# A change to a kernel

A Trainium2 kernel in Tile. Each change is traced through the code before it is run; then its result is given, and at the end why.

## The kernel

This version passes the check below.

~~~python
from contextlib import ExitStack
import concourse.bass as bass
import concourse.tile as tile
from concourse import mybir
from concourse.masks import make_identity
from concourse._compat import with_exitstack
F32 = mybir.dt.float32
I32 = mybir.dt.int32
AF = mybir.ActivationFunctionType
ALU = mybir.AluOpType
AX = mybir.AxisListType
@with_exitstack
def recurrent_moe_kernel(
    ctx: ExitStack,
    tc: tile.TileContext,
    x: bass.AP,
    W_in: bass.AP,
    b_in: bass.AP,
    W_g: bass.AP,
    b_g: bass.AP,
    W_out: bass.AP,
    b_out: bass.AP,
    wg: bass.AP,
    w1: bass.AP,
    w2: bass.AP,
    w3: bass.AP,
    sw1: bass.AP,
    sw2: bass.AP,
    sw3: bass.AP,
    out: bass.AP,
):
    nc = tc.nc
    P = 128
    B, S, D = x.shape
    N = B * S
    SD = W_g.shape[1]
    E = wg.shape[0]
    H = w1.shape[2]
    K = 4
    G = 8
    EG = E // G
    LG = 4
    EPS = 1e-5
    CAP = max(1, int(1.25 * N * K / E))
    SLOTS = E * CAP
    NJ = N // P
    CT = 4
    CW = CT * P
    NC = N // CW
    RT = 8
    NR = NJ // RT
    KD = D // P
    KH = H // P
    XR = D + E + 1
    TR = RT * P
    EJ = CAP // P
    FIRST = (E + 1) * P
    FM = 72
    FS, FG = 32, 64
    BIG = 1.0e30
    GONE = -3.0e38
    x_f = x.rearrange("b s d -> (b s) d")
    out_f = out.rearrange("b s d -> (b s) d")
    PSUM = bass.MemoryType.PSUM
    dram = ctx.enter_context(tc.tile_pool(name="dram", bufs=1, space=bass.MemoryType.DRAM))
    keep = ctx.enter_context(tc.tile_pool(name="keep", bufs=1))
    wpool = ctx.enter_context(tc.tile_pool(name="wpool", bufs=2))
    ps_tp = ctx.enter_context(tc.tile_pool(name="ps_tp", bufs=2, space=PSUM))
    ps_mm = ctx.enter_context(tc.tile_pool(name="ps_mm", bufs=4, space=PSUM))
    ps_o = ctx.enter_context(tc.tile_pool(name="ps_o", bufs=2, space=PSUM))
    xd_d = dram.tile([FIRST + SLOTS, XR], F32, name="xd_d")
    y_d = dram.tile([N + CAP, D], F32, name="y_d")
    ident = keep.tile([P, P], F32, name="ident")
    make_identity(nc, ident)
    used = keep.tile([P, E, EJ], I32, name="used")
    start = keep.tile([1, E, EJ], I32, name="start")
    dump = keep.tile([P, EJ], F32, name="dump")
    s_all = keep.tile([P, NJ, D], F32, name="s_all")
    def mm(ps, pairs):
        for i, (lhsT, rhs) in enumerate(pairs):
            nc.tensor.matmul(ps, lhsT, rhs, start=(i == 0), stop=(i == len(pairs) - 1))
    def apart(key, ins):
        tc.declare_no_dep(ins.ins, group=key, reason="different rows")
        tc.add_to_no_dep_group(key, ins.ins)
    def chunk(rows, c):
        r, h = divmod(c, RT // CT)
        return rows[r * TR : (r + 1) * TR, :].rearrange("(p j) d -> p j d", j=RT)[:, h * CT : (h + 1) * CT, :]
    def load_expert(e):
        w = wpool.tile([P, 3, KD, H], F32, tag="w", name=f"w_{e}")
        for i, src in enumerate((w1, w3, w2)):
            nc.sync.dma_start(out=w[:, i], in_=src[e].rearrange("(k p) h -> p k h", p=P))
        return w
    def glu_hidden(pool, w_a, w_b, xT, n, name):
        hT = pool.tile([P, KH, CW], F32, tag="hT", name=f"hT_{name}")
        for m in range(KH):
            cols = slice(m * P, (m + 1) * P)
            pa = ps_mm.tile([P, CW], F32, tag="mm", name=f"pa_{name}_{m}")
            mm(pa[:, :n], [(w_a[:, k, cols], xT[:, k, :n]) for k in range(KD)])
            pb = ps_mm.tile([P, CW], F32, tag="mm", name=f"pb_{name}_{m}")
            mm(pb[:, :n], [(w_b[:, k, cols], xT[:, k, :n]) for k in range(KD)])
            a = pool.tile([P, CW], F32, tag="silu", name=f"a_{name}_{m}")
            nc.scalar.activation(a[:, :n], pa[:, :n], AF.Silu)
            nc.vector.tensor_tensor(hT[:, m, :n], a[:, :n], pb[:, :n], ALU.mult)
        return hT
    def transpose_in(src, j, p0, p1):
        for k, ps in enumerate((p0, p1)):
            nc.tensor.transpose(ps[:, j * P : (j + 1) * P], src[:, k * P : (k + 1) * P], ident)
    ET = mybir.EngineType
    engines = {ET.PE, ET.DVE, ET.Activation, ET.SP}
    with tc.tile_pool(name="ab", bufs=1) as ab, tc.tile_pool(name="xp", bufs=4) as xp, tc.tile_pool(
        name="rt", bufs=2
    ) as rt, tc.tile_pool(name="sh", bufs=2) as sh, tc.manual_schedule(engines=engines):
        xts, stats, xnT, states = {}, {}, {}, {}
        def load_x(r):
            xt = xp.tile([P, RT, XR], F32, tag="xt", name=f"xt_{r}")
            rows = x_f[r * TR : (r + 1) * TR, :].rearrange("(p j) d -> p j d", j=RT)
            for h in range(0, RT, CT):
                nc.sync.dma_start(out=xt[:, h : h + CT, 0:D], in_=rows[:, h : h + CT, :])
            xts[r] = xt
        load_x(0)
        wg_n = ab.tile([E, D], F32, name="wg_n")
        nc.scalar.dma_start(out=wg_n, in_=wg)
        Win = sh.tile([P, KH, CW], F32, tag="hT", name="Win")[:, :, 0 : D + SD]
        nc.scalar.dma_start(out=Win, in_=W_in.rearrange("(k p) c -> p k c", p=P))
        Wg_e = ab.tile([P, KD, SD], F32, name="Wg_e")
        nc.scalar.dma_start(out=Wg_e, in_=W_g[0:D, :].rearrange("(k p) c -> p k c", p=P))
        Wg_s = ab.tile([SD, SD], F32, name="Wg_s")
        nc.scalar.dma_start(out=Wg_s, in_=W_g[D : D + SD, :])
        bin_e = ab.tile([P, KD], F32, name="bin_e")
        bin_s = ab.tile([SD, 1], F32, name="bin_s")
        fb = ab.tile([P, 1], F32, name="fb")
        with nc.allow_non_contiguous_dma(reason="a bias, once"):
            nc.scalar.dma_start(out=bin_e, in_=b_in[0:D].rearrange("(k p) -> p k", p=P))
            nc.scalar.dma_start(out=bin_s, in_=b_in[D : D + SD].rearrange("(p o) -> p o", o=1))
            nc.scalar.dma_start(out=fb[FS : FS + SD, :], in_=b_in[D : D + SD].rearrange("(p o) -> p o", o=1))
            nc.scalar.dma_start(out=fb[FG : FG + SD, :], in_=b_g.rearrange("(p o) -> p o", o=1))
        load_x(1)
        sw = ab.tile([P, 3, KD, H], F32, name="sw")
        for i, src in enumerate((sw1, sw3, sw2)):
            nc.sync.dma_start(out=sw[:, i], in_=src.rearrange("(k p) h -> p k h", p=P))
        Wo_e = sh.tile([P, CT, D], F32, tag="zt", name="Wo_e")[:, 0:KD, :]
        nc.scalar.dma_start(out=Wo_e, in_=W_out[0:D, :].rearrange("(k p) c -> p k c", p=P))
        bo = ab.tile([1, D], F32, name="bo")
        nc.scalar.dma_start(out=bo, in_=b_out.rearrange("(o d) -> o d", o=1))
        Wo_s = ab.tile([SD + 1, D], F32, name="Wo_s")
        nc.scalar.dma_start(out=Wo_s[0:SD, :], in_=W_out[D : D + SD, :])
        nhalf = ab.tile([P, RT], F32, name="nhalf")
        nc.vector.memset(nhalf, -0.5)
        ones = ab.tile([P, P], F32, name="ones")
        nc.vector.memset(ones, 1.0)
        tri = ab.tile([P, P], F32, name="tri")
        nc.vector.memset(tri, 1.0)
        nc.gpsimd.affine_select(
            out=tri, in_=tri, compare_op=ALU.is_gt, fill=0.0, base=0, pattern=[[1, P]], channel_multiplier=-1
        )
        eoff = ab.tile([P, E], F32, name="eoff")
        nc.gpsimd.iota(eoff, [[CAP, E]], base=CAP + FIRST, channel_multiplier=0, allow_small_or_imprecise_dtypes=True)
        tok_f = ab.tile([P, NR, RT], F32, name="tok_f")
        nc.gpsimd.iota(
            tok_f, [[TR, NR], [1, RT]], base=0, channel_multiplier=RT, allow_small_or_imprecise_dtypes=True
        )
        at = ab.tile([P, EJ], F32, name="at")
        nc.gpsimd.iota(at, [[P, EJ]], base=0, channel_multiplier=1, allow_small_or_imprecise_dtypes=True)
        waste = ab.tile([P, E], F32, name="waste")
        nc.gpsimd.iota(waste, [[P, E]], base=0, channel_multiplier=1, allow_small_or_imprecise_dtypes=True)
        nc.vector.tensor_scalar(dump, at, float(N), None, ALU.add)
        ahead = ab.tile([1, E, EJ], F32, name="ahead")
        nc.gpsimd.iota(ahead, [[P, E * EJ]], base=P, channel_multiplier=0, allow_small_or_imprecise_dtypes=True)
        smask = ab.tile([P, E, RT], F32, name="smask")
        nc.vector.memset(smask, 1.0)
        nc.vector.memset(smask[:, :, 0:1], 0.0)
        hole = ab.tile([P, XR], F32, name="hole")
        nc.vector.memset(hole, 0.0)
        nc.scalar.dma_start(
            out=y_d[N : N + CAP, :].rearrange("(i p) d -> p i d", p=P),
            in_=hole[:, 0:D].unsqueeze(1).to_broadcast([P, EJ, D]),
        )
        nc.scalar.dma_start(out=xd_d[FIRST - P : FIRST, :], in_=hole)
        Gts, Sis = [], []
        for i in range(2):
            Gts.append(ab.tile([SD, TR], F32, name=f"Gt_{i}"))
            Sis.append(ab.tile([SD + 1, TR], F32, name=f"Si_{i}"))
            nc.gpsimd.memset(Sis[i], 1.0)
        Wf = ab.tile([P, KD, FM], F32, name="Wf")
        Wio = ab.tile([P, KD, D], F32, name="Wio")
        WiT = sh.tile([P, CT, D], F32, tag="zt", name="WiT")[:, 0:KD, :]
        WiTs = ab.tile([SD, D], F32, name="WiTs")
        def feature_weights():
            nc.vector.memset(Wf, 0.0)
            pw = ps_tp.tile([P, CW], F32, tag="tp", name="pw")
            for k in range(KD):
                nc.tensor.transpose(pw[:, k * E : (k + 1) * E], wg_n[:, k * P : (k + 1) * P], ident[:E, :E])
            nc.vector.tensor_copy(Wf[:, :, 0:E], pw[:, : KD * E].rearrange("p (k e) -> p k e", k=KD))
            nc.vector.tensor_copy(Wf[:, :, FS : FS + SD], Win[:, :, D : D + SD])
            for m in range(KD):
                pi = ps_tp.tile([P, CW], F32, tag="tp", name=f"pi_{m}")
                for k in range(KD):
                    nc.tensor.transpose(pi[:, k * P : (k + 1) * P], Win[:, k, m * P : (m + 1) * P], ident)
                nc.vector.tensor_copy(WiT[:, m, :], pi[:, 0:D])
            pi = ps_tp.tile([P, CW], F32, tag="tp", name="pi_s")
            for k in range(KD):
                nc.tensor.transpose(pi[:SD, k * P : (k + 1) * P], Win[:, k, D : D + SD], ident)
            nc.vector.tensor_copy(WiTs, pi[:SD, 0:D])
            for k in range(KD):
                ds = slice(k * P, (k + 1) * P)
                pg = ps_o.tile([P, 2, D], F32, tag="o", name=f"pwg_{k}")
                mm(
                    pg[:, 0, 0:SD],
                    [(WiT[:, m, ds], Wg_e[:, m, :]) for m in range(KD)] + [(WiTs[:, ds], Wg_s)],
                )
                nc.vector.tensor_copy(Wf[:, k, FG : FG + SD], pg[:, 0, 0:SD])
            pb_ = ps_o.tile([P, 2, D], F32, tag="o", name="pgb")
            mm(
                pb_[FG : FG + SD, 0, 0:1],
                [(Wg_e[:, m, :], bin_e[:, m : m + 1]) for m in range(KD)] + [(Wg_s, bin_s)],
            )
            nc.vector.tensor_scalar(
                fb[FG : FG + SD, :], pb_[FG : FG + SD, 0, 0:1], fb[FG : FG + SD, :], 0.5, ALU.add, ALU.mult
            )
        def out_weights():
            for k in range(KD):
                ds = slice(k * P, (k + 1) * P)
                pg = ps_o.tile([P, 2, D], F32, tag="o", name=f"pwo_{k}")
                mm(pg[:, 0, :], [(WiT[:, m, ds], Wo_e[:, m, :]) for m in range(KD)])
                nc.vector.tensor_copy(Wio[:, k, :], pg[:, 0, :])
            pb_ = ps_o.tile([P, 2, D], F32, tag="o", name="pob")
            mm(pb_[0:1, 0, :], [(bin_e[:, m : m + 1], Wo_e[:, m, :]) for m in range(KD)])
            nc.vector.tensor_tensor(bo, bo, pb_[0:1, 0, :], ALU.add)
            nc.scalar.dma_start(out=Wo_s[SD : SD + 1, :], in_=bo)
        def scale(r):
            xt = xts[r]
            st6 = xp.tile([P, RT, 6], F32, tag="st6", name=f"st6_{r}")
            mv = xp.tile([P, RT, 2], F32, tag="mv", name=f"mv_{r}")
            for j in range(RT):
                nc.vector.bn_stats(st6[:, j, :], xt[:, j, 0:D])
                nc.vector.bn_aggr(mv[:, j, :], st6[:, j, :])
            rstd = xp.tile([P, RT], F32, tag="rstd", name=f"rstd_{r}")
            nc.vector.tensor_scalar(rstd, mv[:, :, 1], EPS, None, ALU.add)
            nc.gpsimd.tensor_tensor(rstd, rstd, nhalf, ALU.pow)
            stats[r] = mv, rstd
        def norm(r):
            xt = xts[r]
            mv, rstd = stats.pop(r)
            for j in range(RT):
                nc.vector.tensor_scalar(
                    xt[:, j, 0:D], xt[:, j, 0:D], mv[:, j, 0:1], rstd[:, j : j + 1], ALU.subtract, ALU.mult
                )
        def to_features(r, h):
            xt = xts[r]
            xT = xnT[r, h] = xp.tile([P, KD, CW], F32, tag="xnT", name=f"xnT_{r}_{h}")
            p0 = ps_tp.tile([P, CW], F32, tag="tp", name=f"xp0_{r}_{h}")
            p1 = ps_tp.tile([P, CW], F32, tag="tp", name=f"xp1_{r}_{h}")
            for j in range(CT):
                transpose_in(xt[:, h * CT + j, 0:D], j, p0, p1)
            nc.scalar.copy(xT[:, 0, :], p0)
            nc.vector.tensor_copy(xT[:, 1, :], p1)
        def features(r, h):
            xT = xnT[r, h]
            pf = ps_mm.tile([P, CW], F32, tag="mm", name=f"pf_{r}_{h}")
            mm(pf[:FM, :], [(Wf[:, k, :], xT[:, k, :]) for k in range(KD)])
            lT = sh.tile([E, CW], F32, tag="lT", name=f"lT_{r}_{h}")
            nc.scalar.copy(lT, pf[0:E, :])
            def by_time(t):
                return t[0:SD, :].rearrange("s (p j) -> s j p", j=RT)[:, h * CT : (h + 1) * CT, :]
            nc.scalar.activation(
                by_time(Sis[r % 2]),
                pf[FS : FS + SD, :].rearrange("s (j p) -> s j p", j=CT),
                AF.Identity,
                bias=fb[FS : FS + SD, :],
            )
            nc.scalar.activation(
                by_time(Gts[r % 2]),
                pf[FG : FG + SD, :].rearrange("s (j p) -> s j p", j=CT),
                AF.Tanh,
                bias=fb[FG : FG + SD, :],
                scale=0.5,
            )
            return lT
        def logits(lg, lT, h):
            for j in range(CT):
                nc.tensor.transpose(lg[:, h * CT + j, :], lT[:, j * P : (j + 1) * P], ident[:E, :E])
        def recur(r):
            g, s = Gts[r % 2], Sis[r % 2][0:SD, :]
            nc.vector.tensor_scalar(g, g, 0.5, 0.5, ALU.mult, ALU.add)
            nc.vector.scalar_tensor_tensor(s, g, 1.0, s, ALU.subtract, ALU.mult)
            first = (r * TR) % S == 0
            before = 0.0 if first else Sis[(r - 1) % 2][0:SD, TR - 1 : TR]
            nc.vector.tensor_tensor_scan(s, g, s, before, ALU.mult, ALU.subtract)
        def project(r, j):
            st = Sis[r % 2][0 : SD + 1, :].rearrange("s (p j) -> s j p", j=RT)
            po = ps_o.tile([P, 2, D], F32, tag="o", name=f"po_{r}_{j}")
            for i in range(2):
                h, jj = divmod(j + i, CT)
                tk = slice(jj * P, (jj + 1) * P)
                mm(
                    po[:, i, :],
                    [(xnT[r, h][:, k, tk], Wio[:, k, :]) for k in range(KD)] + [(st[:, j + i, :], Wo_s)],
                )
            nc.scalar.copy(s_all[:, r * RT + j : r * RT + j + 2, :], po)
        wide = [P, RT, E]
        def choose(r, lg):
            xt = xts[r]
            gs = rt.tile([P, RT, G], F32, tag="gs", name=f"gs_{r}")
            nc.vector.tensor_reduce(gs, lg.rearrange("p j (g i) -> p j g i", g=G), AX.X, ALU.max)
            g8 = rt.tile([P, RT, 8], F32, tag="g8", name=f"g8_{r}")
            for j in range(RT):
                nc.vector.max(g8[:, j, :], gs[:, j, :])
            nc.vector.memset(g8[:, :, LG:8], -GONE)
            gb = rt.tile([P, RT, G], F32, tag="gb", name=f"gb_{r}")
            for j in range(RT):
                nc.vector.match_replace(gb[:, j, :], g8[:, j, :], gs[:, j, :], GONE)
            nc.vector.tensor_scalar(gb, gb, GONE, -BIG, ALU.is_gt, ALU.mult)
            ml = rt.tile(wide, F32, tag="ml", name=f"ml_{r}")
            nc.vector.tensor_tensor(
                ml.rearrange("p j (g i) -> p j g i", g=G),
                lg.rearrange("p j (g i) -> p j g i", g=G),
                gb.unsqueeze(3).to_broadcast([P, RT, G, EG]),
                ALU.add,
            )
            v8 = rt.tile([P, RT, 8], F32, tag="v8", name=f"v8_{r}")
            for j in range(RT):
                nc.vector.max(v8[:, j, :], ml[:, j, :])
            ex = rt.tile(wide, F32, tag="ex", name=f"ex_{r}")
            nc.vector.tensor_tensor(ex, lg, v8[:, :, 0:1].to_broadcast(wide), ALU.subtract)
            nc.scalar.activation(ex, ex, AF.Exp)
            nc.vector.memset(v8[:, :, K:8], -GONE)
            mr = rt.tile(wide, F32, tag="sl", name=f"mr_{r}")
            for j in range(RT):
                nc.vector.match_replace(mr[:, j, :], v8[:, j, :], ml[:, j, :], GONE)
            M = rt.tile([P, E, RT], F32, tag="M", name=f"M_{r}")
            nc.vector.tensor_scalar(M.rearrange("p e j -> p j e"), mr, GONE, None, ALU.is_equal)
            cum = rt.tile([P, E, RT], F32, tag="cum", name=f"cum_{r}")
            nc.vector.tensor_tensor_scan(
                cum.rearrange("p e j -> p (e j)"),
                smask.rearrange("p e j -> p (e j)"),
                M.rearrange("p e j -> p (e j)"),
                0.0,
                ALU.mult,
                ALU.add,
            )
            Z = rt.tile([P, RT], F32, tag="Z", name=f"Z_{r}")
            nc.vector.tensor_reduce(Z, ex, AX.X, ALU.add)
            nc.vector.tensor_tensor(ex, ex, M.rearrange("p e j -> p j e"), ALU.mult)
            z4 = rt.tile([P, RT], F32, tag="z4", name=f"z4_{r}")
            nc.vector.tensor_reduce(z4, ex, AX.X, ALU.add)
            nc.vector.scalar_tensor_tensor(z4, Z, 1e-9, z4, ALU.mult, ALU.add)
            nc.vector.reciprocal(z4, z4)
            nc.vector.tensor_tensor(
                xt[:, :, D : D + E], ex, z4.unsqueeze(2).to_broadcast(wide), ALU.mult
            )
            nc.vector.tensor_copy(xt[:, :, XR - 1], tok_f[:, r, :])
            return M, cum
        def count(r, cum):
            pc = ps_mm.tile([P, 2, E], F32, tag="mm", name=f"pc_{r}")
            nc.tensor.matmul(pc[:, 0, :], ones, cum[:, :, RT - 1], start=True, stop=True)
            nc.tensor.matmul(pc[:, 1, :], tri, cum[:, :, RT - 1], start=True, stop=True)
            return pc
        carry = ab.tile([P, E], F32, name="carry")
        nc.vector.memset(carry, -(CAP + 1.0))
        def place(r, M, cum, pc):
            base = rt.tile([P, E], F32, tag="base", name=f"base_{r}")
            nc.vector.tensor_tensor(base, pc[:, 1, :], carry, ALU.add)
            nc.vector.tensor_tensor(carry, pc[:, 0, :], carry, ALU.add)
            ejs = [P, E, RT]
            pos = rt.tile(ejs, F32, tag="pos", name=f"pos_{r}")
            nc.vector.tensor_tensor(pos, cum, base.unsqueeze(2).to_broadcast(ejs), ALU.add)
            nc.vector.scalar_tensor_tensor(M, pos, 0.0, M, ALU.is_lt, ALU.mult)
            nc.vector.tensor_tensor(pos, pos, eoff.unsqueeze(2).to_broadcast(ejs), ALU.add)
            sl = rt.tile(wide, F32, tag="sl", name=f"sl_{r}")
            nc.vector.tensor_tensor(sl.rearrange("p j e -> p e j"), pos, M, ALU.mult)
            t8 = rt.tile([P, RT, 8], F32, tag="t8", name=f"t8_{r}")
            for j in range(RT):
                nc.vector.max(t8[:, j, :], sl[:, j, :])
            put = rt.tile([P, RT, K], I32, tag="put", name=f"put_{r}")
            nc.vector.tensor_scalar(put, t8[:, :, 0:K], at[:, 0:1], None, ALU.max)
            return put
        def send(index, rows):
            apart(
                "xd",
                nc.gpsimd.indirect_dma_start(
                    out=xd_d,
                    out_offset=bass.IndirectOffsetOnAxis(ap=index, axis=0),
                    in_=rows,
                    in_offset=None,
                ),
            )
        def dispatch(r, put, j0, j1):
            for j in range(j0, j1):
                for k in range(K):
                    send(put[:, j, k : k + 1], xts[r][:, j, :])
        def shared_out(c, hT):
            zt = sh.tile([P, CT, D], F32, tag="zt", name=f"zt_{c}")
            for j in range(0, CT, 2):
                pz = ps_o.tile([P, 2, D], F32, tag="o", name=f"pz_{c}_{j}")
                for i in range(2):
                    tk = slice((j + i) * P, (j + i + 1) * P)
                    mm(pz[:, i, :], [(hT[:, m, tk], sw[:, 2, m, :]) for m in range(KH)])
                nc.scalar.copy(zt[:, j : j + 2, :], pz)
            nc.sync.dma_start(out=chunk(y_d, c), in_=zt)
        scale(0)
        feature_weights()
        norm(0)
        scale(1)
        late = None
        for r in range(NR + 1):
            new, old = r < NR, r > 0
            c = 2 * (r - 1)
            if r + 2 < NR:
                load_x(r + 2)
            if new:
                to_features(r, 0)
            if old:
                project(r - 1, 0)
            if late is not None:
                shared_out(c - 1, late)
            if new:
                l0 = features(r, 0)
                to_features(r, 1)
            if old:
                project(r - 1, 2)
            if new:
                l1 = features(r, 1)
                lg = ps_tp.tile([P, RT, E], F32, tag="tp", name=f"lg_{r}")
                logits(lg, l0, 0)
                logits(lg, l1, 1)
                M, cum = choose(r, lg)
            if r == 0:
                out_weights()
            if old:
                hT = glu_hidden(sh, sw[:, 0], sw[:, 1], xnT[r - 1, 0], CW, f"s{c}")
                project(r - 1, 4)
                project(r - 1, 6)
            if new:
                pc = count(r, cum)
                put = place(r, M, cum, pc)
                dispatch(r, put, 0, RT // 2)
                recur(r)
            if r + 1 < NR:
                norm(r + 1)
            if old:
                shared_out(c, hT)
                late = glu_hidden(sh, sw[:, 0], sw[:, 1], xnT[r - 1, 1], CW, f"s{c + 1}")
            if r + 2 < NR:
                scale(r + 2)
            if new:
                dispatch(r, put, RT // 2, RT)
        shared_out(NC - 1, late)
        nc.vector.tensor_scalar(carry, carry, 1.0, None, ALU.add)
        free = ab.tile([P, E], F32, name="free")
        nc.vector.tensor_scalar(free, carry, at[:, 0:1], None, ALU.add)
        room = ab.tile([P, E], F32, name="room")
        nc.vector.tensor_scalar(room, free, 0.0, None, ALU.is_lt)
        nc.vector.tensor_tensor(free, free, eoff, ALU.add)
        nc.vector.tensor_tensor(free, free, room, ALU.mult)
        free_i = ab.tile([P, E], I32, name="free_i")
        nc.vector.tensor_tensor(free_i, free, waste, ALU.max)
        for e in range(E):
            send(free_i[:, e : e + 1], hole)
        nc.vector.tensor_scalar(carry, carry, float(CAP), None, ALU.add)
        eje = [P, E, EJ]
        nc.vector.tensor_tensor(
            used, at.unsqueeze(1).to_broadcast(eje), carry.unsqueeze(2).to_broadcast(eje), ALU.is_lt
        )
        any_f = ab.tile([1, E, EJ], F32, name="any_f")
        nc.vector.tensor_tensor(
            any_f,
            at[0:1, :].unsqueeze(1).to_broadcast([1, E, EJ]),
            carry[0:1, :].unsqueeze(2).to_broadcast([1, E, EJ]),
            ALU.is_lt,
        )
        nc.vector.tensor_tensor(any_f, any_f, ahead, ALU.mult)
        nc.vector.tensor_scalar(start, any_f, float(FIRST - P), None, ALU.add)
        first_w = load_expert(0)
    spans = [(i, min(CW, CAP - i)) for i in range(0, CAP, CW)]
    NX = NC - 3
    with tc.tile_pool(name="moe", bufs=2, reuse_waits="tile") as mp, tc.tile_pool(
        name="fin", bufs=NX, reuse_waits="tile"
    ) as fin, tc.manual_schedule(
        engines=engines
    ):
        jobs = [(e, s0, n) for e in range(E) for s0, n in spans]
        ws, xes, rows, xTs, hTs = {0: first_w}, {}, {}, {}, {}
        def load_slots(t):
            e, s0, n = jobs[t]
            xe = xes[t] = mp.tile([P, CT, XR], F32, tag="xe", bufs=5, name=f"xe_{e}_{s0}")
            for j in range(n // P):
                i = s0 // P + j
                row0 = nc.sync.value_load(start[0:1, e, i : i + 1], min_val=FIRST - P, max_val=FIRST + SLOTS - P)
                nc.sync.dma_start(out=xe[:, j, :], in_=xd_d[bass.ds(row0, P), :])
        def turn(t):
            e, s0, n = jobs[t]
            m, j0 = n // P, s0 // P
            xe = xes[t]
            p0 = ps_tp.tile([P, CW], F32, tag="tp", name=f"ep0_{e}_{s0}")
            p1 = ps_tp.tile([P, CW], F32, tag="tp", name=f"ep1_{e}_{s0}")
            for j in range(m):
                transpose_in(xe[:, j, :], j, p0, p1)
            xT = xTs[t] = mp.tile([P, KD, CW], F32, tag="xT", name=f"xT_{e}_{s0}")
            nc.vector.tensor_copy(xT[:, 0, :n], p0[:, :n])
            nc.vector.tensor_copy(xT[:, 1, :n], p1[:, :n])
            row_f = mp.tile([P, CT], F32, tag="row_f", name=f"rf_{e}_{s0}")
            nc.vector.tensor_copy(row_f[:, :m], dump[:, j0 : j0 + m])
            nc.vector.copy_predicated(row_f[:, :m], used[:, e, j0 : j0 + m], xe[:, :m, XR - 1])
            row = rows[t] = mp.tile([P, CT], I32, tag="row", bufs=4, name=f"row_{e}_{s0}")
            nc.vector.tensor_copy(row[:, :m], row_f[:, :m])
        def expert_out(t):
            e, s0, n = jobs[t]
            w, xe, row, hT = ws[e], xes.pop(t), rows.pop(t), hTs.pop(t)
            ob = mp.tile([P, CT, D], F32, tag="ob", bufs=3, name=f"ob_{e}_{s0}")
            for j0 in range(0, n // P, 2):
                po = ps_o.tile([P, 2, D], F32, tag="o", name=f"eo_{e}_{s0}_{j0}")
                for i in range(2):
                    tk = slice((j0 + i) * P, (j0 + i + 1) * P)
                    mm(po[:, i, :], [(hT[:, m, tk], w[:, 2, m, :]) for m in range(KH)])
                for i in range(2):
                    j = j0 + i
                    nc.scalar.activation(ob[:, j, :], po[:, i, :], AF.Copy, scale=xe[:, j, D + e : D + e + 1])
                    apart(
                        f"y{e}",
                        nc.gpsimd.indirect_dma_start(
                            out=y_d,
                            out_offset=bass.IndirectOffsetOnAxis(ap=row[:, j : j + 1], axis=0),
                            in_=ob[:, j, :],
                            in_offset=None,
                            compute_op=ALU.add,
                        ),
                    )
        xr = [None] * NC
        def load_residual(c):
            xr[c] = fin.tile([P, CT, D], F32, tag="xr", name=f"xr_{c}")
            nc.sync.dma_start(out=xr[c], in_=chunk(x_f, c))
        for t in range(-2, len(jobs) + 2):
            if t + 2 < len(jobs):
                load_slots(t + 2)
            if 0 <= t < len(jobs):
                turn(t)
            if 0 <= t - 1 < len(jobs):
                e, s0, n = jobs[t - 1]
                hTs[t - 1] = glu_hidden(mp, ws[e][:, 0], ws[e][:, 1], xTs.pop(t - 1), n, f"{e}_{s0}")
            if t >= 2:
                expert_out(t - 2)
            e, s0 = divmod(t - 1, len(spans))
            if t > 0 and s0 == 0 and e + 1 < E:
                ws[e + 1] = load_expert(e + 1)
            if t >= 0 and t % 5 == 4 and t // 5 < NX:
                load_residual(t // 5)
        for c in range(NC):
            y = mp.tile([P, CT, D], F32, tag="y", bufs=3, name=f"y_{c}")
            nc.sync.dma_start(out=y, in_=chunk(y_d, c))
            if xr[c] is None:
                load_residual(c)
            nc.scalar.activation(y, y, AF.Silu)
            nc.vector.tensor_tensor(y, y, s_all[:, c * CT : (c + 1) * CT, :], ALU.mult)
            nc.vector.tensor_tensor(xr[c], xr[c], y, ALU.add)
            nc.scalar.dma_start(out=chunk(out_f, c), in_=xr[c])
_INS = [
    "L0_attn_x",
    "L0_attn_W_in",
    "L0_attn_b_in",
    "L0_attn_W_g",
    "L0_attn_b_g",
    "L0_attn_W_out",
    "L0_attn_b_out",
    "L0_ffn_wg",
    "L0_ffn_w1",
    "L0_ffn_w2",
    "L0_ffn_w3",
    "L0_ffn_sw1",
    "L0_ffn_sw2",
    "L0_ffn_sw3",
]
def kernel(**inputs):
    import numpy as _np
    import concourse.bacc as _bacc
    import concourse.tile as _tile
    from concourse import mybir as _mybir
    from concourse.bass_utils import run_bass_kernel_spmd as _run
    nc = _bacc.Bacc("TRN2", target_bir_lowering=False, num_devices=1)
    arrays, args = {}, []
    for name in _INS:
        a = _np.ascontiguousarray(inputs[name])
        arrays[f"in_{name}_dram"] = a
        args.append(nc.dram_tensor(f"in_{name}_dram", a.shape, _mybir.dt.from_np(a.dtype), kind="ExternalInput").ap())
    shape = inputs["L0_attn_x"].shape
    args.append(nc.dram_tensor("out_0_dram", shape, _mybir.dt.float32, kind="ExternalOutput").ap())
    with _tile.TileContext(nc) as tc:
        recurrent_moe_kernel(tc, *args)
    r = _run(nc, [arrays], core_ids=[0])
    return r.results[0]["out_0_dram"]
~~~

## The check

Each version is built for the chip and then run in the instruction-level simulator with its race detector on. The run must end, and the outputs must be finite and agree with the reference within bounds. A version can fail by a data race, a semaphore race, a deadlock, NaN or inf, wrong values, a read of memory that it has not written, or a refusal by the build. The simulator fills memory that was never written with NaN and refuses most reads of bytes that still belong to an earlier tile. Tile gives a tile its slot at its first write; tiles of one tag take their slots in the order in which the code first writes them, while other ready work may be reordered; a deadlock over slots is found when the kernel is built.

## Change 1, to the kernel above

~~~diff
--- before.py
+++ after.py
@@ -73,6 +73,7 @@
     ident = keep.tile([P, P], F32, name="ident")
     make_identity(nc, ident)
     used = keep.tile([P, E, EJ], I32, name="used")
+    need = keep.tile([1, E, EJ], I32, name="need")
     start = keep.tile([1, E, EJ], I32, name="start")
     dump = keep.tile([P, EJ], F32, name="dump")
     s_all = keep.tile([P, NJ, D], F32, name="s_all")
@@ -461,17 +462,18 @@
         nc.vector.tensor_tensor(
             used, at.unsqueeze(1).to_broadcast(eje), carry.unsqueeze(2).to_broadcast(eje), ALU.is_lt
         )
-        any_f = ab.tile([1, E, EJ], F32, name="any_f")
+        any_f = sh.tile([P, CW], F32, tag="silu", name="any_f")[0:1, 0 : E * EJ].rearrange("p (e j) -> p e j", e=E)
         nc.vector.tensor_tensor(
             any_f,
             at[0:1, :].unsqueeze(1).to_broadcast([1, E, EJ]),
             carry[0:1, :].unsqueeze(2).to_broadcast([1, E, EJ]),
             ALU.is_lt,
         )
+        nc.vector.tensor_copy(need, any_f)
         nc.vector.tensor_tensor(any_f, any_f, ahead, ALU.mult)
         nc.vector.tensor_scalar(start, any_f, float(FIRST - P), None, ALU.add)
         first_w = load_expert(0)
-    spans = [(i, min(CW, CAP - i)) for i in range(0, CAP, CW)]
+    spans = [(0, CW)] + [(i, 2 * P) for i in range(CW, CAP, 2 * P)]
     NX = NC - 3
     with tc.tile_pool(name="moe", bufs=2, reuse_waits="tile") as mp, tc.tile_pool(
         name="fin", bufs=NX, reuse_waits="tile"
@@ -487,14 +489,23 @@
                 i = s0 // P + j
                 row0 = nc.sync.value_load(start[0:1, e, i : i + 1], min_val=FIRST - P, max_val=FIRST + SLOTS - P)
                 nc.sync.dma_start(out=xe[:, j, :], in_=xd_d[bass.ds(row0, P), :])
+        regs = {}
+        def maybe(t):
+            e, s0, n = jobs[t]
+            if s0 == 0:
+                return ExitStack()
+            if t not in regs:
+                regs[t] = nc.tensor.value_load(need[0:1, e, s0 // P : s0 // P + 1], min_val=0, max_val=1)
+            return tc.If(regs[t] > 0)
         def turn(t):
             e, s0, n = jobs[t]
             m, j0 = n // P, s0 // P
             xe = xes[t]
             p0 = ps_tp.tile([P, CW], F32, tag="tp", name=f"ep0_{e}_{s0}")
             p1 = ps_tp.tile([P, CW], F32, tag="tp", name=f"ep1_{e}_{s0}")
-            for j in range(m):
-                transpose_in(xe[:, j, :], j, p0, p1)
+            with maybe(t):
+                for j in range(m):
+                    transpose_in(xe[:, j, :], j, p0, p1)
             xT = xTs[t] = mp.tile([P, KD, CW], F32, tag="xT", name=f"xT_{e}_{s0}")
             nc.vector.tensor_copy(xT[:, 0, :n], p0[:, :n])
             nc.vector.tensor_copy(xT[:, 1, :n], p1[:, :n])
~~~

### Trace

1. The diff, hunk by hunk.
 - `need`, a new `keep` tile [1, E, EJ] I32 in SBUF.
 - `any_f` moves from its own `ab` tile to a slice of an `sh` tile of tag "silu", [P, CW] F32, and `need` is written from it.
 - `spans` changes from steps of CW to one CW span followed by 2*P spans; this alters `jobs` and every index derived from it.
 - `maybe(t)` loads a PE register from `need` and opens `tc.If`.
 - In `turn`, the transposes into `p0` and `p1` (PSUM tag "tp", 2 buffers) sit under that condition. The two copies out of them do not.

2. Shapes. `FS = 32` follows `Wf[:, :, 0:E]`, so E is at most 32. `EG = E // G` with K = 4 and LG = 4 fits E = 32. D is 256, from the two tiles p0 and p1 and KD = 2. CAP = int(1.25*N*4/32) = 0.15625*N. `expert_out` walks blocks in pairs, so in the old code CAP/128 had to be even. N = 8192 fits and gives CAP = 1280, EJ = 10 and NC = 16. The exact N is not printed; the argument below needs only CAP greater than 512.

3. Do the new spans cover CAP? Old: (0,512), (512,512), (1024,256). New: (0,512), (512,256), (768,256), (1024,256). 512 + 3*256 = 1280, blocks 0..9, every n/P even. Jobs go from 96 to 128. The weight logic divides by `len(spans)` = 4: at t = 1, e = 0 and s0 = 0, so expert 1 is loaded. At t = 5 expert 2 is loaded. `glu_hidden` for job t-1 = 4 (expert 1) has run by then, but `expert_out(t - 2)` for job 3 (expert 0) ran just before too, so slot 0 of "w" has had its last reader in program order. This closes. Residual loads: t = 4, 9, ..., 64 for NX = 13, inside 128.

4. Lifetimes with more jobs. "xe" has 5 buffers: load at t+2, last use at t-2, five live jobs, t-2..t+2. The load of t+2 comes before `expert_out(t-2)` in the same trip and takes the fifth slot. The count is unchanged, since it goes by job. "row" has 4 buffers and three live rows. Nothing here depends on the span width.

5. `any_f`. The slice is [0:1, 0:320] of a 512-column tile, rearranged as p (e j) with e=E, which gives [1, 32, 10]. It is written by the is_lt op, read by `tensor_copy(need, any_f)`, then overwritten in place by the multiply with `ahead`. Is `need` taken before the multiply? Yes, in program order, and both touch `any_f`, so Tile orders them. The earlier silu tiles' readers end in `glu_hidden`, and their release gates the slot. The values 0.0 or 1.0 become I32 0 or 1, inside `min_val=0, max_val=1`. VectorE writes 4-byte SBUF on partition 0 only, which is legal.

6. `need` read by PE. `value_load(need[0:1, e, s0 // P : s0 // P + 1])` reads a written `keep` tile after the first phase. Index s0//P is 4, 6 or 8, under 10. The flag is block s0//P's: is s0 below the expert's count at partition 0? If that first block is empty, the second is too. If it is used, both are transposed. The condition itself is right. Each register is used once; what the builder does with them is not printed.

7. Which branches are taken? `carry` becomes the expert's count of chosen tokens (−(CAP+1) + count, +1, +CAP). The average count is N*K/E = 1024. Block 8 (s0 = 1024) is needed only when count > 1024. The counts sum to 32*1024, so unless every one is exactly 1024, at least one expert lies below 1024, and an expert at exactly 1024 has flag 0 as well. Some job with s0 = 1024 is therefore skipped on any input.

8. A skipped job by hand. `p0 = ps_tp.tile(... tag="tp")` and `p1` are new tiles. Under `with maybe(t)`, the only writers are the `nc.tensor.transpose` calls in `transpose_in`; with flag 0 none executes. Then `nc.vector.tensor_copy(xT[:, 0, :n], p0[:, :n])` and the same for p1 run unconditionally. The question is who wrote those bytes under the name `ep0_{e}_1024`: nobody. The two tp slots hold the transposes of the last job that was not skipped, such as `ep0_{e}_768`, or older ones. The physical bits are old finite numbers, so no NaN is expected from the hardware.

9. Would the values harm the result if the read were allowed? `used` is 0 for those slots, so `row_f` keeps `dump`, which is N + slot. The scale `xe[:, j, D + e]` comes from the block at FIRST-P, since `start` = 0 + FIRST - P, and `hole` was written there as zeros. The scatter therefore adds finite*0 to dump rows outside the output. Wrong values are not the fault; the copy's read is. The check refuses most reads of bytes that still belong to an earlier tile, and this is such a read on a path that some expert surely takes.

10. Ordering around the conditional. PE waits for the slot's release by DVE's copies of an earlier job, and DVE waits for the transposes. When they are skipped, Tile has to balance the semaphores across the If; it generates all of these itself. The Trainium skill does not say how this is done, and no hang follows from the printed lines. Bank collision: job t's copies touch the tp slots only, while the later matmuls use the "mm" and "o" banks. No race is seen.

11. Weighing. The spans, the slot lifetimes, `any_f` and the flag's meaning hold. The unconditional copies from `p0` and `p1` after skipped transposes read PSUM tiles that were never written, in slots last owned by an earlier job. This is certain for at least one expert at s0 = 1024, and it comes before any output comparison. The remaining doubt is whether the simulator accounts the tile as owned despite the skipped branch, in which case the harmless data would let it pass. The forecast is a refused read of another tile's data.

Verdict before the run: it reads memory that it has not written, or goes out of bounds (chance of passing: 23 in 100).

### Result

The version read memory that it had not written, or went out of bounds.

~~~text
RuntimeError: Attempt to read data for psum tensor ep0_0_1024_3516 (id: 219) accessed memory that's potentially conflicting with
  - ep0_0_768_3425 (line 504, id: 211)
~~~

## Trying a fix

Steps 8 and 11 found it: the refused read is of `ep0_0_1024` (id 219), expert 0 with s0 = 1024; the bytes are still those of `ep0_0_768` (id 211), to which line 504 belongs. The repair tried is to write both `p0` and `p1` also when the branch is skipped.

~~~diff
--- before.py
+++ after.py
@@ -504,4 +504,7 @@
             p0 = ps_tp.tile([P, CW], F32, tag="tp", name=f"ep0_{e}_{s0}")
             p1 = ps_tp.tile([P, CW], F32, tag="tp", name=f"ep1_{e}_{s0}")
+            if s0 > 0:
+                nc.vector.memset(p0[:, :n], 0.0)
+                nc.vector.memset(p1[:, :n], 0.0)
             with maybe(t):
                 for j in range(m):
~~~

The memsets write all n columns that the two copies read, on either path. A taken branch overwrites them; a skipped one gives zero hidden values and adds zero to dump rows. No tile is added, and the slots are released by earlier copies on the same engine. The new risk is the ordering from VectorE into the conditional and back, with waits that a skipped branch must balance. The refused read shows that VectorE already got past one such skip, so a pass is likely. Chance of passing: 80 in 100.

The patched version passed the check.

The run confirms that writing both tiles ahead of the conditional ends the refused read, and that no second fault shows in the simulator; it was not run on a chip. The patch cures the fault and keeps the conditional. It also orders the transposes of a taken branch after the memsets, which only a skipped branch needs. No run shown tests one memset alone, or other inputs.

## Why change 1 failed

The deciding rule is the simulator's, stated under "The check": it refuses most reads of bytes that still belong to an earlier tile. In the simulator a tile takes over the bytes of its slot by a write that runs, not by its name or by a write in a branch that is skipped. Before the change the transposes ran for every job, ahead of the copies.

On a chip the stale values are likely harmless (not run). A skipped job has all slots empty, so `row` points at dump rows from N on, and the scale comes from the zeroed `hole` rows. The old PSUM contents are finite transposes, and finite times 0 is added to rows outside the output. This holds if Tile balances its semaphores across the `If`, which the printed lines do not show.

The trace in hindsight. The forecast was right, by the real cause, and step 8 decided it. Recounted: 4 spans and 128 jobs against 96, five live "xe", three live rows, residuals at t = 4 to 64. One sentence of step 2 is false: it says that the argument needs "only CAP greater than 512", which is not enough. The average count is 0.8*CAP, and step 7's certainty needs the last span to start at or above it, so CAP - 256 must be at least 0.8*CAP, which means CAP of at least 1280. With CAP = 768 the average would be about 614, above the start at 512, and every job could be taken. The figures of steps 2 and 7 rest on unprinted shapes (N = 8192, E = 32). The message names a span that starts at 1024. With CAP a multiple of 256, from the pairing in step 2, CAP is then at least 1280, so some job of the last span is skipped on any input. The message also settles step 11's doubt: the skipped branch does not make the new tile owner of the bytes. On step 10, the patched version keeps the `If` and ended with no deadlock or race in the simulator; how Tile balances the semaphores is still not shown by the printed lines.

To carry over. When a change puts the writes of a freshly allocated tile under a runtime `If`, check that every read of that tile follows a write that runs on each path to the read, by the same condition or by a write outside it, even where later masking makes the values irrelevant.
